# A change to a kernel

A Trainium2 kernel in raw Bass. Each change is traced through the code before it is run; then its result is given, and at the end why.

## The inputs

From the reference program:

~~~python
kernel_name = 'mk_hybrid_d1_jaxref_r4_1c4de5'
~~~

The reference program's inputs, by name, type and shape:

~~~text
L0_attn_a_x: float32 [1, 2048, 512]
L0_attn_a_w_project: float32 [1536, 512]
L0_attn_a_w_out: float32 [512, 512]
L0_attn_b_time_decay: float32 [512]
L0_attn_b_time_first: float32 [512]
L0_attn_b_time_mix_k: float32 [1, 1, 512]
L0_attn_b_time_mix_v: float32 [1, 1, 512]
L0_attn_b_time_mix_r: float32 [1, 1, 512]
L0_attn_b_key_w: float32 [512, 512]
L0_attn_b_value_w: float32 [512, 512]
L0_attn_b_receptance_w: float32 [512, 512]
L0_attn_b_output_w: float32 [512, 512]
L0_ffn_gate_w: float32 [512, 32]
L0_ffn_w_gate: float32 [32, 512, 352]
L0_ffn_w_up: float32 [32, 512, 352]
L0_ffn_w_down: float32 [32, 352, 512]
L0_ffn_sw_gate: float32 [512, 704]
L0_ffn_sw_up: float32 [512, 704]
L0_ffn_sw_down: float32 [704, 512]
~~~

## The kernel

This version passes the check below. Parts that the changes do not touch are left out, as marked.

~~~python
import math
from contextlib import ExitStack
import numpy as np
import concourse.bass as bass
from concourse import mybir
F32 = mybir.dt.float32
F32R = mybir.dt.float32r
BF16 = mybir.dt.bfloat16
I32 = mybir.dt.int32
U32 = mybir.dt.uint32
ALU = mybir.AluOpType
ACT = mybir.ActivationFunctionType
# ... lines 13 to 15 left out
D = 512
KD = D // P
NT = T // P
BT = 4
NB = NT // BT
BW = BT * P
# ... lines 22 to 28 left out
        self.eng, self.sem, self.n = eng, sem, 0
# ... lines 30 to 34 left out
    def link(self, instruction):
        self.step(instruction)
        self.wait()
# ... lines 38 to 40 left out
    def sem(self, name):
        self.sems.append(self.nc.alloc_semaphore(name=name))
        return self.sems[-1]
# ... lines 44 to 53 left out
class Norm:
    def __init__(self, k, name, scope, n_blocks=NB, stats=None):
# ... lines 56 to 61 left out
        self.half = scope.enter_context(nc.sbuf_tensor(f"{name}_half", [P, n_blocks, BT], F32))
# ... lines 63 to 65 left out
    def vector_stats(self, chain, b, x, tile_loaded=None):
        v = chain.eng
        for t in range(BT):
            if tile_loaded is not None:
                v.wait_ge(tile_loaded[t], 16)
            chain.step(v.bn_stats(self.stats[:, b, t, :], x[:, t, :]))
# ... lines 72 to 79 left out
    def vector_rstd(self, chain, b):
        v = chain.eng
        v.wait_ge(self.std_ready, b + 1)
        chain.link(v.reciprocal(self.r0[:, b, :], self.std[:, b, :]))
        chain.link(v.tensor_tensor(self.half[:, b, :], self.r0[:, b, :], self.r0[:, b, :], ALU.mult))
        chain.link(v.tensor_tensor(self.half[:, b, :], self.half[:, b, :], self.var[:, b, :], ALU.mult))
        chain.link(v.tensor_scalar(self.half[:, b, :], self.half[:, b, :], -0.5, 1.5, ALU.mult, ALU.add))
        chain.link(v.tensor_tensor(self.rstd[:, b, :], self.r0[:, b, :], self.half[:, b, :], ALU.mult))
# ... lines 88 to 90 left out
def make_identity(pool, ident, blank_sem, done_sem):
    pool.memset(ident, 0.0).then_inc(blank_sem, 1)
    pool.wait_ge(blank_sem, 1)
    pool.affine_select(out=ident, in_=ident, compare_op=ALU.not_equal, fill=1.0, base=0,
                       pattern=[[-1, P]], channel_multiplier=1).then_inc(done_sem, 1)
def stage_qkv(k, x, wqkv, ident, values, qk_hi, qk_lo):
    nc = k.nc
    with ExitStack() as s:
        def sb(name, shape, dt=F32):
            return s.enter_context(nc.sbuf_tensor(name, shape, dt))
# ... lines 101 to 133 left out
        part = lambda i: slice(i * D, (i + 1) * D)
        quarter = lambda g: slice(g * P, (g + 1) * P)
        k.clear_past()
        with nc.Block() as block:
# ... lines 138 to 163 left out
            def _(pool):
                make_identity(pool, ident, blank, ident_ready)
            @block.scalar
            def _(act):
                def high_rows(b, c):
# ... lines 169 to 172 left out
                    act.activation(xT_hi[:, b % 2, c, :], p_turn[:, n % 2, :], ACT.Copy).then_inc(xT_hi_ready, 1)
                def high_quarter(g):
                    act.wait_ge(w_first[g], 16)
                    act.activation(w_hi[:, :, quarter(g)], raw(0)[:, :, quarter(g)], ACT.Copy).then_inc(w_first_hi, 1)
                def high_weights(i):
                    act.wait_ge(w_loaded, 16 * i)
                    act.activation(w_hi[:, :, part(i)], raw(i), ACT.Copy).then_inc(w_hi_ready, 1)
# ... lines 180 to 188 left out
                for b in range(NB):
                    if 1 <= b < NB - 1:
                        norm.scalar_root(act, b + 1)
                    for i in range(PER):
# ... lines 193 to 200 left out
                        if i < NQK:
# ... lines 202 to 204 left out
                            act.activation(hi[:, q % NS, :], p_mm[:, n % 4, :], ACT.Copy).then_inc(hi_ready, 1)
                        else:
                            t = b * BT + i - NQK
                            act.activation(values[:, t, :], p_mm[:, n % 4, :], ACT.Copy).then_inc(v_ready, 1)
# ... lines 209 to 254 left out
            def _(pe):
                def turn(b, c):
# ... lines 257 to 261 left out
                    for t in range(BT):
                        m = pe.transpose(p_turn[:, n % 2, t * P:(t + 1) * P], x_in[:, b * BT + t, c * P:(c + 1) * P], ident)
# ... lines 264 to 267 left out
                for b in range(NB):
                    if b >= 1:
                        pe.wait_ge(xT_lo_ready, (b + 1) * KD)
                    for i in range(PER):
# ... lines 272 to 284 left out
                        for p, (c, xs, ws) in enumerate(parts):
# ... lines 286 to 297 left out
def stage_attention(k, ident, values, qk_hi, qk_lo, shift_rows, heads_out, x, resid, wo):
# ... lines 299 to 307 left out
    last_step = [m for m, (j, kt) in enumerate(steps) if kt == (j + 1) * BT - 1]
    NSTEP = len(steps)
    DIAGONAL = [m for m, (j, kt) in enumerate(steps) if kt >= j * BT]
# ... lines 311 to 334 left out
    fill_at = {(kind, m, x if kind == "row" else 0): at for at, (kind, m, x) in enumerate(fill_order)}
    pair_at = {(kind, m, x if kind == "row" else 0): at for at, (kind, m, x) in enumerate(pair_order)}
    STRIDE = -(-(len(pair_order) - 1) // NRING) * NRING
    with ExitStack() as s:
        def sb(name, shape, dt=F32):
            return s.enter_context(nc.sbuf_tensor(name, shape, dt))
# ... lines 341 to 355 left out
        p_out = s.enter_context(nc.psum_tensor("b_p_out", [P, BW], F32))
# ... lines 357 to 399 left out
        def bank(kind, m, x=0, filling=False):
            return (fill_at if filling else pair_at)[kind, m, x] % NRING
        def load_first(eng, stack, offset, j):
            at = slice(j * BW, (j + 1) * BW)
# ... lines 404 to 408 left out
        with nc.Block() as block:
# ... lines 410 to 440 left out
            def _(sp):
                def load_stacks(n, i):
                    for h in range(HPAIR):
                        for part, (q, kk) in enumerate(((qk_hi, qk_hi), (qk_hi, qk_lo), (qk_lo, qk_hi))):
                            dst = slice(part * HD, (part + 1) * HD)
# ... lines 446 to 456 left out
                def pair(n, i, next_loads):
# ... lines 458 to 470 left out
                    else:
                        sp.wait_ge(v_ready, NPAIR)
                        sp.dma_start(values[:, 0:KD, :], wo).then_inc(wo_loaded, 16)
                        for b in range(NB):
                            sp.dma_start(resid[:, place_of(b):place_of(b) + BT, :], rows(x)[:, b * BT:(b + 1) * BT, :]).then_inc(x_loaded, 16)
# ... lines 476 to 485 left out
            def _(act):
# ... lines 487 to 489 left out
                def copy_shift(n, j, ring):
# ... lines 491 to 494 left out
                    act.activation(shift_t[:], p_ring[0:2 * NMAX, ring, 0:P], ACT.Copy).then_inc(shift_copied, 1)
                def copy_out(n, j):
                    act.wait_ge(probs_free, n * NSTEP + last_step[j] + 1 + NPROB)
                    act.activation(out_t[:, j % 2, :], p_out[:], ACT.Copy).then_inc(out_free, 1)
# ... lines 499 to 522 left out
            def _(v):
# ... lines 524 to 545 left out
                def block_out(n, j, ring):
# ... lines 547 to 551 left out
                    v.reciprocal(recip[:], turned_out[:, :, :, HD:HD + 1]).then_inc(recip_ready, 1)
# ... lines 553 to 579 left out
            def _(pe):
# ... lines 581 to 613 left out
                def turn_shift(n, j, ring):
                    pe.wait_ge(shift_ready, n * NB + j + 1)
                    pe.transpose(p_ring[:, ring, 0:P], shift[:].rearrange("p a t -> p (a t)"), ident).then_inc(shift_turned, 1)
# ... lines 617 to 627 left out
                def products(n, i, m):
# ... lines 629 to 638 left out
                    for h in range(HPAIR):
                        mm = pe.matmul(p_out[h * HV:(h + 1) * HV, d:BW], v_pair[i][:, kt, h, :], probs[:, m % NPROB, h, 0:BW - d],
                                       start=(kt == 0), stop=(m in last_step))
                    mm.then_inc(probs_free, 1)
                def turn_out(n, j, ring):
                    pe.wait_ge(out_free, n * NB + j + 1)
                    for t in range(BT):
                        mm = pe.transpose(p_ring[:, ring, t * P:(t + 1) * P], out_t[:, j % 2, t * P:(t + 1) * P], ident)
                    mm.then_inc(out_turned, 1)
                def pair(n, i, next_loads):
                    if is_first(n):
                        for at, (kind, m, x) in enumerate(fill_order):
# ... lines 651 to 692 left out
def stage_attn_out(k, w, ident, heads, resid, row_stats):
    nc = k.nc
    with ExitStack() as s:
        def sb(name, shape, dt=F32):
            return s.enter_context(nc.sbuf_tensor(name, shape, dt))
# ... lines 698 to 707 left out
        with nc.Block() as block:
            @block.scalar
            def _(act):
                def high_heads(t):
# ... lines 712 to 714 left out
                    act.activation(heads_hi[:, t % 2, :, :], p_turn[:, t % 2, :, :], ACT.Copy).then_inc(hi_ready, 1)
                act.activation(w_hi[:], w, ACT.Copy).then_inc(w_hi_ready, 1)
# ... lines 717 to 719 left out
            def _(v):
# ... lines 721 to 723 left out
                def add_rows(t):
                    place = place_of(t // BT) + t % BT
                    v.wait_ge(product, t + 1)
                    v.tensor_tensor(resid[:, place, :], p_mm[:, t % 2, :], resid[:, place, :], ALU.add).then_inc(added, 1)
                    v.wait_ge(added, t + 1)
                    v.bn_stats(row_stats[:, t // BT, t % BT, :], resid[:, place, :]).then_inc(stats_ready, 1)
# ... lines 730 to 737 left out
            def _(pe):
                def turn(t):
                    if t >= 2:
                        pe.wait_ge(lo_ready, t - 1)
                    for c in range(KD):
                        m = pe.transpose(p_turn[:, t % 2, c, :], heads[:, t, c * P:(c + 1) * P], ident)
# ... lines 744 to 783 left out
def place_of(b):
    return ORDER.index(b) * BT
# ... lines 786 to 807 left out
class Dispatch:
    def __init__(self, k, scope, name):
        def sb(what, shape, dt):
            return scope.enter_context(k.nc.sbuf_tensor(f"{name}_{what}", shape, dt))
# ... lines 812 to 820 left out
def stage_router(k, name, ident, resid, row_stats, gate_w, shared_up, shared_down, xn_rows, acc_rows, disp, first, weights):
# ... lines 822 to 825 left out
    with ExitStack() as s:
        def sb(what, shape, dt=F32):
            return s.enter_context(nc.sbuf_tensor(f"{name}_{what}", shape, dt))
# ... lines 829 to 842 left out
        top = sb("top", [P, NT, 8])
# ... lines 844 to 869 left out
        with nc.sbuf_tensor(f"{name}_xT_f1", [P, KD, BW], F32) as xT_f[1]:
# ... lines 871 to 889 left out
        norm = Norm(k, f"{name}_norm", s, stats=row_stats)
        with nc.sbuf_tensor(f"{name}_xT_f0", [P, KD, BW], F32) as xT_f[0]:
            pass
        wdown_hi = sb("wdown_hi", [P, NF, D], F32R)
        with nc.sbuf_tensor(f"{name}_wdown", [P, NF, D], F32) as wdown:
# ... lines 895 to 902 left out
        with ExitStack() as early:
            def sb_early(what, shape, dt=F32):
                return early.enter_context(nc.sbuf_tensor(f"{name}_{what}", shape, dt))
# ... lines 906 to 919 left out
        def sem(what):
            return k.sem(f"{name}_{what}")
# ... lines 922 to 929 left out
        top_ready, exp_ready, weights_ready, weights_stored = sem("top_ready"), sem("exp_ready"), sem("weights_ready"), sem("weights_stored")
# ... lines 931 to 941 left out
        FIRST = [slice(0, PIECE), slice(PIECE, WORDS)]
# ... lines 943 to 953 left out
        UP_HALF = [slice(0, NF * P), slice(NF * P, NG * P)]
        k.clear_past()
        with nc.Block() as block:
            @block.sync
            def _(sp):
# ... lines 959 to 965 left out
                for b in range(NB):
                    sp.wait_ge(normed, (b + 1) * BT)
                    sp.dma_start(xn_out[:, b * BT:(b + 1) * BT, :], xn[:, b % 2 * BT:(b % 2 + 1) * BT, :]).then_inc(xn_stored[b % 2], 16)
                    if b == 1:
                        sp.dma_start(wdown[:, 0:FULL, :], shared_down[0:FULL * P, :].rearrange("(c p) d -> p c d", p=P)).then_inc(down_loaded, 16)
                        for half in (slice(0, TAIL), slice(TAIL, P)):
                            sp.dma_start(wdown[half, FULL, :], shared_down[FULL * P:SM, :]).then_inc(down_loaded, 16)
# ... lines 973 to 1045 left out
            def _(act):
                def copy_block(b):
                    for c in range(KD):
# ... lines 1049 to 1051 left out
                        act.activation(xT_f[b % 2][:, c, :], turn_banks[c], ACT.Copy).then_inc(xTf_ready, 1)
                def copy_logits(b):
# ... lines 1054 to 1056 left out
                    act.activation(logits_t[:, b % 2, :], p_mm[:, 2 + b % 2, :], ACT.Copy).then_inc(logits_t_ready, 1)
                def high_rows(i):
                    for c in range(KD):
                        act.wait_ge(group_done, i * PER + c + 1)
                        act.activation(xT_hi[:, c, :], p_mm[:, (i * PER + c) % 4, :], ACT.Copy).then_inc(xT_hi_ready, 1)
# ... lines 1062 to 1070 left out
                def high_hidden(i, f):
# ... lines 1072 to 1076 left out
                    act.activation(hidden_hi[0:z, f, :], h[0:z, m % 2, :], ACT.Copy).then_inc(hidden_hi_ready, 1)
                def high_shared(i):
                    act.wait_ge(up_loaded[i], 16)
                    act.activation(wup_hi[:, :, UP_HALF[i]], wup[i][:], ACT.Copy).then_inc(up_hi_ready, 1)
# ... lines 1081 to 1091 left out
                for c in range(KD):
                    act.wait_ge(xTf_ready, ORDER[0] * KD + c + 1)
                    act.activation(xT_hi[:, c, :], xT_f[ORDER[0] % 2][:, c, :], ACT.Copy).then_inc(xT_hi_ready, 1)
# ... lines 1095 to 1098 left out
                act.activation(wdown_hi[:], wdown[:], ACT.Copy).then_inc(down_hi_ready, 1)
                act.wait_ge(turned_logits, NB)
                act.wait_ge(up_lo_ready, 2)
                for i in range(NB):
                    if i >= 1:
                        high_rows(i)
                    for f in range(NF):
# ... lines 1106 to 1108 left out
                        if i == NB - 1 and f in (3, 4):
                            act.wait_ge(first_loaded, 16)
                            act.wait_ge(group_done, i * PER + KD)
                            act.activation(first.hi[:, FIRST[f - 3]], first.raw[:, FIRST[f - 3]], ACT.Copy).then_inc(first_hi_ready, 1)
# ... lines 1113 to 1117 left out
                act.activation(first.hi[:, WORDS:WORDS + PIECE], first.raw[:, WORDS:WORDS + PIECE], ACT.Copy).then_inc(first_hi_ready, 1)
                for t in range(2):
                    act.wait_ge(first_turned, t + 1)
                    act.activation(first.rows_hi[:, t, :, :], p_mm[:, t, :].rearrange("p (c w) -> p c w", c=KD), ACT.Copy).then_inc(first_rows_hi_ready, 1)
            @block.vector
            def _(v):
# ... lines 1124 to 1138 left out
                def add_rows(n):
# ... lines 1140 to 1144 left out
                    v.tensor_tensor(acc[:, n % 2, :], down_banks[n % 2], resid[:, n, :], ALU.add).then_inc(acc_ready, 1)
# ... lines 1146 to 1161 left out
                chain.link(v.reciprocal(norm.r0[:], norm.std[:]))
                chain.link(v.tensor_tensor(norm.half[:], norm.r0[:], norm.r0[:], ALU.mult))
                chain.link(v.tensor_tensor(norm.half[:], norm.half[:], norm.var[:], ALU.mult))
                chain.link(v.tensor_scalar(norm.half[:], norm.half[:], -0.5, 1.5, ALU.mult, ALU.add))
                chain.link(v.tensor_tensor(norm.rstd[:], norm.r0[:], norm.half[:], ALU.mult))
                for b in range(NB):
# ... lines 1168 to 1170 left out
                    for t in range(BT):
                        norm.vector_normalize(v, b, t, xn[:, b % 2 * BT + t, :], resid[:, place_of(b) + t, :]).then_inc(normed, 1)
# ... lines 1173 to 1198 left out
                for t in range(NT):
                    v.max(top[:, t, :], masked[:, t, :]).then_inc(top_ready, 1)
                v.wait_ge(top_ready, NT)
                for t in range(NT):
                    chain.step(v.max_index(top_id[:, t, :], top[:, t, :], masked[:, t, :]))
# ... lines 1204 to 1277 left out
                chain.link(v.reciprocal(weight[:], weight[:]))
                chain.link(v.tensor_tensor(weight[:].rearrange("p t e -> p (t e)"), weight[:].rearrange("p t e -> p (t e)"), taken_b[:], ALU.mult))
                chain.link(v.tensor_reduce(weight_sum[:], weight[:], AX.X, ALU.add))
                chain.link(v.reciprocal(weight_sum[:], weight_sum[:]))
                v.tensor_tensor(weight[:], weight[:], weight_sum[:].unsqueeze(2).to_broadcast([P, NT, E]), ALU.mult).then_inc(weights_ready, 1)
                def read_columns(first, outs):
                    v.wait_ge(column_row_ready, first + 1)
                    for n, out in enumerate(outs):
                        v.tensor_copy(out[:], column_row[:, n * 2 * P:n * 2 * P + COLUMNS]).then_inc(column_row_read, 1)
                for i in range(1, NB):
# ... lines 1288 to 1291 left out
                    for f in range(NF):
# ... lines 1293 to 1328 left out
                        if (i, f) == (2, 2):
# ... lines 1330 to 1333 left out
                            chain.link(v.tensor_tensor(diagonal[0:E, 0, :], total[0:E, :], ident[0:E, 0:E], ALU.mult))
                            chain.link(v.memset(ended[0:E, 0, E - 1:E], float(COLUMNS)))
                            chain.link(v.tensor_tensor(diagonal[0:E, 1, :], ended[0:E, 0, :], ident[0:E, 0:E], ALU.mult))
# ... lines 1337 to 1359 left out
            def _(pe):
                def turn_early(b):
                    pe.wait_ge(normed, (b + 1) * BT)
                    for c in range(KD):
                        if b >= 1:
                            pe.wait_ge(xTf_ready, (b - 1) * KD + c + 1)
                        for t in range(BT):
                            m = pe.transpose(turn_banks[c][:, t * P:(t + 1) * P], xn[:, b % 2 * BT + t, c * P:(c + 1) * P], ident)
# ... lines 1368 to 1394 left out
                def turn(i):
# ... lines 1396 to 1398 left out
                    for c in range(KD):
                        q = i * PER + c
                        wait_bank(q)
                        for t in range(BT):
                            m = pe.transpose(p_mm[:, q % 4, t * P:(t + 1) * P], xn[:, slot * BT + t, c * P:(c + 1) * P], ident)
                        m.then_inc(group_done, 1)
                def up(i):
                    pe.wait_ge(xT_lo_ready, (i + 1) * KD)
                    for g in range(NG):
# ... lines 1408 to 1412 left out
                        for n, (c, ws, xs) in enumerate(parts):
# ... lines 1414 to 1418 left out
                        if (i, g) == (2, 6):
                            pe.wait_ge(absent_ready, 1)
                            pe.wait_ge(column_row_read, 5)
                            pe.transpose(count_bank[0:E, 0:P], absent1[:], ident).then_inc(absent_turned, 1)
# ... lines 1423 to 1460 left out
                def turn_first(t):
                    pe.wait_ge(first_gathered[t], 16)
                    for c in range(KD):
                        m = pe.transpose(p_mm[:, t, c * P:(c + 1) * P], first.rows_in[:, t, c * P:(c + 1) * P], ident)
# ... lines 1465 to 1471 left out
                def column_rows(first):
                    pe.wait_ge(columns_ready, 2)
                    for n in range(2 if first < 2 else 1):
                        for half in range(2):
                            m = pe.matmul(column_row[:, (2 * n + half) * P:(2 * n + half + 1) * P], of_column[:, 2 * first + n, half:half + 1], ident, start=True, stop=True)
# ... lines 1477 to 1508 left out
def stage_experts(k, name, ident, weights, xn_rows, acc_rows, disp, first):
    nc = k.nc
    with ExitStack() as s:
        def sb(what, shape, dt=F32):
            return s.enter_context(nc.sbuf_tensor(f"{name}_{what}", shape, dt))
        NY = 3
# ... lines 1515 to 1522 left out
        y = sb("y", [P, NY, D])
# ... lines 1524 to 1528 left out
        def sem(what):
            return k.sem(f"{name}_{what}")
# ... lines 1531 to 1536 left out
        tiles_done, y_ready, y_free, added = sem("tiles_done"), sem("y_ready"), sem("y_free"), sem("added")
# ... lines 1538 to 1540 left out
        SECOND = [slice(WORDS, WORDS + PIECE), slice(WORDS + PIECE, 2 * WORDS)]
# ... lines 1542 to 1551 left out
        with nc.Block() as block:
# ... lines 1553 to 1568 left out
            def _(pool):
# ... lines 1570 to 1574 left out
                def add(t, i, n):
                    pool.wait_ge(ids_out_ready, t + 1)
                    pool.sem_inc(add_order, 1)
                    pool.wait_ge(y_ready, t + 1)
# ... lines 1579 to 1586 left out
                pool.sem_inc(y_free, NY - 1)
# ... lines 1588 to 1592 left out
                with pool.Fori(0, MAX_TURNS) as r:
                    with pool.If(r < n_turns):
                        for q in range(PER_TURN):
                            t = in_turn(r, q)
                            add(t - 1, (1 + q) % NROWS, (1 + q) % NY)
# ... lines 1598 to 1607 left out
            def _(act):
                def copy_rows(t, i):
                    act.wait_ge(turned, t + 1)
                    act.activation(rows_hi[:, i, :, :], p_turn[:], ACT.Copy).then_inc(rows_hi_ready, 1)
# ... lines 1612 to 1617 left out
                def split_next(t, loads, source, place):
# ... lines 1619 to 1625 left out
                    act.activation(hi[:, bass.ds(place, PIECE)], raw[:, bass.ds(source, PIECE)], ACT.Copy).then_inc(split_hi_ready, 1)
                def copy_hidden(t, i):
                    act.wait_ge(hidden_turned, t + 1)
                    act.activation(hidden_hi[:, i, :, :], p_hid[:], ACT.Copy).then_inc(hidden_hi_ready, 1)
                def scale_y(t, i, n, slot):
# ... lines 1631 to 1634 left out
                    act.activation(y[:, n, :], p_y[:, i, :], ACT.Copy, scale=weight).then_inc(y_ready, 1)
# ... lines 1636 to 1639 left out
                act.activation(hi[:, SECOND[1]], raw[:, SECOND[1]], ACT.Copy).then_inc(split_hi_ready, 1)
# ... lines 1641 to 1649 left out
                with act.Fori(0, MAX_TURNS) as r:
                    with act.If(r < n_turns):
                        for q in range(PER_TURN):
# ... lines 1653 to 1656 left out
                            scale_y(t - 1, 1 - i, (1 + q) % NY, (1 + q) % NROWS)
# ... lines 1658 to 1713 left out
            def _(pe):
                def turn_rows(n, i, count):
                    if count is not None:
                        pe.wait_ge(gathered[n], count * 16)
                    for c in range(KD):
                        m = pe.transpose(p_turn[:, c, :], rows_in[:, n, c * P:(c + 1) * P], ident)
                    m.then_inc(turned, 1)
                def up(t, i, at):
                    pe.wait_ge(split_done, 2 if isinstance(t, int) else t + 2)
                    pe.wait_ge(rows_lo_ready, t + 1)
                    for g, p_g in enumerate((p_gate, p_up)):
# ... lines 1725 to 1730 left out
                def turn_hidden(t, i):
                    pe.wait_ge(hidden_ready, t + 1)
                    for c in range(MC):
                        m = pe.transpose(p_hid[:, c, :], hidden[:, i, c * P:(c + 1) * P], ident)
# ... lines 1735 to 1773 left out
def stage_rwkv(k, ident, x_rows, mixes, decay, first, w_kvr, w_out, half_rows, resid, row_stats):
    nc = k.nc
    K_, V_, R_ = range(3)
    PP_, BB_, AA_ = range(3)
    UNITS = NB * KD
    NV, NY = 3, 4
    with ExitStack() as s:
        def sb(what, shape, dt=F32):
            return s.enter_context(nc.sbuf_tensor(f"r_{what}", shape, dt))
# ... lines 1783 to 1795 left out
        vv = sb("v", [P, NV, BW])
        er = sb("er", [P, NV, BW])
        delta = sb("delta", [P, 2, BW])
        kt = sb("kt", [P, 2, 2, BW])
        e = sb("e", [P, NV, 2, BW])
        ev = sb("ev", [P, 2, BW])
        top = sb("top", [P, 2, BW])
        below = sb("below", [P, BW])
        y = sb("y", [P, NY, BW])
        state = sb("state", [P, 3, KD, BW + 1])
        x_add = sb("x_add", [P, BT, D])
        norm = Norm(k, "r_norm", s)
        p_turn = s.enter_context(nc.psum_tensor("r_p_turn", [P, BW], F32))
        p_mm = s.enter_context(nc.psum_tensor("r_p_mm", [P, 3, BW], F32))
        p_out = s.enter_context(nc.psum_tensor("r_p_out", [P, BT, D], F32))
        def sem(what):
            return k.sem(f"r_{what}")
        x_first = [sem(f"x_first{t}") for t in range(BT)]
        x_loaded = [sem(f"x_loaded{i}") for i in range(2)]
        w_loaded = [sem(f"w_loaded{j}") for j in range(3)]
        vec_loaded, wo_loaded = sem("vec_loaded"), sem("wo_loaded")
        steps, act_steps, pool_steps = sem("vector_steps"), sem("scalar_steps"), sem("pool_steps")
        w_exp, vec_ready = sem("w_exp"), sem("vec_ready")
        normed, turned, xT_ready = sem("normed"), sem("turned"), sem("xT_ready")
# ... lines 1820 to 1826 stand in the diff
        STORED = NB // 2
        assert sorted(ORDER[:STORED]) == list(range(STORED, NB))
        def shifted_of(b, j):
            return y if (b, j) == (1, V_) else shifted
        k.clear_past()
        with nc.Block() as block:
            @block.sync
            def _(sp):
                for t in range(BT):
                    sp.dma_start(xn[:, 0, t, :], x_tiles[:, t, :]).then_inc(x_first[t], 16)
                sp.dma_start(mix[:], mixes).then_inc(vec_loaded, 16)
                sp.dma_start(w[:], decay).then_inc(vec_loaded, 16)
                sp.dma_start(u[:], first).then_inc(vec_loaded, 16)
                for j in range(3):
                    sp.dma_start(wkvr[:, j, :, :], w_kvr[:, j, :, :]).then_inc(w_loaded[j], 16)
                sp.dma_start(xn[:, 1, :, :], x_tiles[:, BT:2 * BT, :]).then_inc(x_loaded[1], 16)
                sp.dma_start(wo[:], w_out).then_inc(wo_loaded, 16)
                for t in range(BT):
                    sp.dma_start(x_add[:, t, :], x_tiles[:, t, :]).then_inc(x_add_loaded[t], 16)
                for b in range(2, NB):
                    sp.wait_ge(turned, (b - 1) * BT)
                    sp.dma_start(xn[:, b % 2, :, :], x_tiles[:, b * BT:(b + 1) * BT, :]).then_inc(x_loaded[b % 2], 16)
                for b in range(NB - 1):
                    for t in range(BT):
                        sp.wait_ge(out_added, b * BT + t + 1)
                        if b < STORED:
                            sp.dma_start(half_tiles[:, b * BT + t, :], x_add[:, t, :]).then_inc(out_stored[t], 16)
                    for t in range(BT):
                        if b < STORED:
                            sp.wait_ge(out_stored[t], 16 * (b + 1))
                        sp.dma_start(x_add[:, t, :], x_tiles[:, (b + 1) * BT + t, :]).then_inc(x_add_loaded[t], 16)
                    if b == STORED - 1:
                        sp.wait_ge(product, (NB - 1) * KD * 3)
                        sp.wait_ge(mixed_ready, 3 * NB)
                        for half in range(STORED):
                            sp.dma_start(resid[:, place_of(half):place_of(half) + BT, :], half_tiles[:, half * BT:(half + 1) * BT, :]).then_inc(resid_loaded, 16)
                sp.wait_ge(resid_loaded, 16 * STORED)
            @block.gpsimd
            def _(pool):
                chain = Chain(pool, pool_steps)
                def fraction_top(n):
                    c = n % KD
                    pool.wait_ge(e_ready, n + 1)
                    chain.step(pool.tensor_tensor(vv[:, n % NV, :], e[:, n % NV, 1, :], vv[:, n % NV, :], ALU.mult))
                    pool.wait_ge(scans_done, 2 * (n + 1))
                    if n >= 2:
                        pool.wait_ge(y_ready, n - 1)
                    chain.step(pool.tensor_tensor(top[:, n % 2, :], e[:, n % NV, 0, :], state[:, AA_, c, 0:BW], ALU.mult))
                    chain.wait()
                    pool.tensor_tensor(top[:, n % 2, :], top[:, n % 2, :], vv[:, n % NV, :], ALU.add).then_inc(top_ready, 1)
                for n in range(UNITS):
                    if n >= 2:
                        pool.wait_ge(division_begun, n - 1)
                    pool.wait_ge(kt_ready, n + 1)
                    pool.wait_ge(copied, 3 * n + V_ + 1)
                    if n >= 2:
                        pool.wait_ge(scans_done, 2 * (n - 1))
                    chain.link(pool.tensor_tensor(ev[:, n % 2, :], kt[:, n % 2, 1, :], vv[:, n % NV, :], ALU.mult))
                    pool.sem_inc(ev_ready, 1)
# ... lines 1886 to 1892 stand in the diff
                chain = Chain(act, act_steps)
                def copy_rows(b, t):
                    if t == 0 and b >= 1:
                        act.wait_ge(scaled, 3 * KD + (b - 1) * 6 * KD)
                        act.wait_ge(mixed_ready, 3)
                        chain.link(act.activation(xT[:, :, 0:1], xT[:, :, BW:BW + 1], ACT.Copy))
                    act.wait_ge(turned, b * BT + t + 1)
                    src = p_out[:, t, :] if b == 0 else p_turn[:]
                    act.activation(xT[:, :, 1 + t * P:1 + (t + 1) * P], src.rearrange("p (c t) -> p c t", c=KD), ACT.Copy).then_inc(xT_ready, 1)
                def scale_rows(b, j):
                    act.wait_ge(xT_ready, (b + 1) * BT)
                    if b >= 2:
                        act.wait_ge(product, (b - 1) * KD * 3)
                    for c in range(KD):
                        act.activation(mixed[:, b % 2, j, c, :], xT[:, c, 1:BW + 1], ACT.Copy, scale=mix[:, j, c:c + 1]).then_inc(scaled, 1)
                def scale_shifted(b, j):
                    into = shifted_of(b, j)
                    if (b, j) == (1, R_):
                        act.wait_ge(mixed_ready, 4)
                    elif b >= 2:
                        act.wait_ge(mixed_ready, b * 3 + j)
                    for c in range(KD):
                        act.activation(into[:, c, :], xT[:, c, 0:BW], ACT.Copy, scale=mix1[:, j, c:c + 1]).then_inc(scaled, 1)
                def copy_product(n, j):
                    act.wait_ge(product, 3 * n + j + 1)
                    if j == K_:
                        if n >= 2:
                            act.wait_ge(delta_ready, n - 1)
                        act.activation(kk[:, n % 2, :], p_mm[:, j, :], ACT.Copy).then_inc(copied, 1)
                    elif j == V_:
                        if n >= NV:
                            act.wait_ge(top_ready, n - NV + 1)
                        act.activation(vv[:, n % NV, :], p_mm[:, j, :], ACT.Copy).then_inc(copied, 1)
                    else:
                        if n >= NV:
                            act.wait_ge(y_ready, n - NV + 1)
                        act.activation(er[:, n % NV, :], p_mm[:, j, :], ACT.Exp, scale=-1.0).then_inc(copied, 1)
                def keep_take(n):
                    c = n % KD
                    act.wait_ge(delta_ready, n + 1)
                    if n >= 2:
                        act.wait_ge(scans_done, 2 * (n - 1))
# ... lines 1935 to 1937 left out
                def past_now(n):
                    c = n % KD
                    if n >= NV:
                        act.wait_ge(y_ready, n - NV + 1)
                    chain.step(act.activation(e[:, n % NV, 0, :], delta[:, n % 2, :], ACT.Relu, bias=u[:, c:c + 1]))
                    chain.link(act.activation(e[:, n % NV, 1, :], delta[:, n % 2, :], ACT.Relu, bias=u_neg[:, c:c + 1], scale=-1.0))
                    act.activation(e[:, n % NV, :, :], e[:, n % NV, :, :], ACT.Exp, scale=-1.0).then_inc(e_ready, 1)
# ... lines 1945 to 1953 left out
                for n in range(UNITS):
# ... lines 1955 to 1957 left out
                    if n == 2:
                        scale_shifted(1, K_)
                    elif ahead and c >= 2:
                        scale_rows(b + 1, c - 1)
                    elif ahead and n >= 1:
                        copy_rows(b + 1, 2 * c)
                    keep_take(n)
                    if n == 0:
                        copy_rows(1, 0)
                    copy_product(n, V_)
                    if ahead and c < 2:
                        copy_rows(b + 1, 2 * c + 1)
                    if n == 2:
                        scale_rows(1, V_)
                    if ahead and c == 1 and b >= 1:
                        scale_rows(b + 1, K_)
                    if ahead and c >= 1 and n != 1:
                        scale_shifted(b + 1, c - 1)
                    past_now(n)
                    copy_product(n, R_)
                    if n == 1:
# ... lines 1979 to 1984 stand in the diff
                def normalize(b):
                    norm.vector_rstd(chain, b)
                    for t in range(BT):
                        norm.vector_normalize(v, b, t, xn[:, b % 2, t, :], xn[:, b % 2, t, :]).then_inc(normed, 1)
                def stats(b):
                    v.wait_ge(x_loaded[b % 2], 16 * (b // 2 + b % 2))
                    norm.vector_stats(chain, b, xn[:, b % 2, :, :])
                def finish_mix(b, j):
                    if b == 0:
                        for c in range(KD):
                            v.wait_ge(scaled, j * KD + c + 1)
                            chain.step(v.scalar_tensor_tensor(mixed[:, 0, j, c, :], xT[:, c, 0:BW], mix1[:, j, c:c + 1], mixed[:, 0, j, c, :], ALU.mult, ALU.add))
                        chain.wait()
                        v.sem_inc(mixed_ready, 1)
                    else:
                        v.wait_ge(scaled, 3 * KD + ((b - 1) * 3 + j + 1) * 2 * KD)
                        v.tensor_tensor(mixed[:, b % 2, j, :, :], mixed[:, b % 2, j, :, :], shifted_of(b, j)[:], ALU.add).then_inc(mixed_ready, 1)
                def advance_peak(n):
                    c = n % KD
                    v.wait_ge(copied, 3 * n + K_ + 1)
                    chain.link(v.tensor_tensor_scan(state[:, PP_, c, 1:BW + 1], w[:, c:c + 1].to_broadcast([P, BW]), kk[:, n % 2, :], state[:, PP_, c, 0:1], ALU.add, ALU.max))
                    if n >= 2:
                        v.wait_ge(e_ready, n - 1)
                    v.tensor_tensor(delta[:, n % 2, :], kk[:, n % 2, :], state[:, PP_, c, 0:BW], ALU.subtract).then_inc(delta_ready, 1)
                def sums(n):
                    c = n % KD
                    v.wait_ge(kt_ready, n + 1)
                    v.tensor_tensor_scan(state[:, BB_, c, 1:BW + 1], kt[:, n % 2, 0, :], kt[:, n % 2, 1, :], state[:, BB_, c, 0:1], ALU.mult, ALU.add).then_inc(scans_done, 1)
                    v.wait_ge(ev_ready, n + 1)
                    v.tensor_tensor_scan(state[:, AA_, c, 1:BW + 1], kt[:, n % 2, 0, :], ev[:, n % 2, :], state[:, AA_, c, 0:1], ALU.mult, ALU.add).then_inc(scans_done, 1)
                def divide(n):
                    c = n % KD
                    v.wait_ge(scans_done, 2 * n + 1)
                    v.wait_ge(e_ready, n + 1)
                    chain.link(v.tensor_tensor(below[:], e[:, n % NV, 0, :], state[:, BB_, c, 0:BW], ALU.mult))
                    chain.link(v.tensor_tensor(below[:], below[:], e[:, n % NV, 1, :], ALU.add))
                    v.wait_ge(copied, 3 * n + R_ + 1)
# ... lines 2022 to 2027 stand in the diff
                    v.wait_ge(top_ready, n + 1)
                    if n >= NY:
                        v.wait_ge(y_used, n - NY + 1)
                    v.tensor_tensor(y[:, n % NY, :], top[:, n % 2, :], below[:], ALU.mult).then_inc(y_ready, 1)
                    v.wait_ge(y_ready, n + 1)
                    if n + KD < UNITS:
                        v.wait_ge(scans_done, 2 * n + 2)
                        v.wait_ge(delta_ready, n + 1)
                        chain.link(v.tensor_copy(state[:, :, c, 0:1], state[:, :, c, BW:BW + 1]))
                def add_out(b):
                    for t in range(BT):
                        if t < BT - 1:
# ... lines 2040 to 2051 stand in the diff
                    for t in range(BT):
                        v.bn_stats(row_stats[:, b, t, :], resid[:, place_of(b) + t, :]).then_inc(row_stats_ready, 1)
                chain.step(v.memset(xT[:, :, 0:1], 0.0))
                chain.step(v.memset(state[:, PP_, :, 0:1], NEG))
                chain.link(v.memset(state[:, BB_:AA_ + 1, :, 0:1], 0.0))
                for t in range(BT):
                    v.wait_ge(x_first[t], 16)
                    chain.step(v.bn_stats(norm.stats[:, 0, t, :], xn[:, 0, t, :]))
                chain.wait()
                for t in range(BT):
                    chain.step(v.bn_aggr(norm.mean_var[:, 0, t, :], norm.stats[:, 0, t, :]))
                chain.wait()
                v.tensor_scalar(norm.var[:, 0, :], norm.mean_var[:, 0, :, 1], EPS, None, ALU.add).then_inc(norm.var_ready, 1)
                normalize(0)
                v.wait_ge(w_exp, 1)
                v.wait_ge(vec_loaded, 48)
                v.tensor_scalar(mix1[:], mix[:], -1.0, 1.0, ALU.mult, ALU.add).then_inc(vec_ready, 1)
                v.tensor_scalar(w[:], w_neg[:], -1.0, None, ALU.mult).then_inc(vec_ready, 1)
                v.tensor_scalar(u_neg[:], u[:], -1.0, None, ALU.mult).then_inc(vec_ready, 1)
                v.wait_ge(vec_ready, 3)
                v.wait_ge(xT_ready, BT)
                finish_mix(0, K_)
# ... lines 2074 to 2080 stand in the diff
                    if n < UNITS:
                        advance_peak(n)
                    if n == 0:
                        normalize(1)
                    if n == 3:
                        finish_mix(1, V_)
                        v.wait_ge(mixed_ready, 3 + V_ + 1)
                    if n >= 3:
                        quotients(n - 3)
                    if c == 3 and 1 <= b < NB:
                        add_out(b - 1)
                    if n < UNITS and b + 2 < NB and c == 1:
# ... lines 2093 to 2107 stand in the diff
                def turn(b, t):
                    pe.wait_ge(normed, b * BT + t + 1)
                    if b * BT + t > BT:
                        pe.wait_ge(xT_ready, b * BT + t)
                    dst = p_out[:, t, :] if b == 0 else p_turn[:]
                    for c in range(KD):
                        m = pe.transpose(dst[:, c * P:(c + 1) * P], xn[:, b % 2, t, c * P:(c + 1) * P], ident)
                    m.then_inc(turned, 1)
                def project(n, j):
                    b, c = n // KD, n % KD
                    if b == 0 and c == 0:
                        pe.wait_ge(w_loaded[j], 16)
                    if c == 0:
                        pe.wait_ge(mixed_ready, b * 3 + j + 1)
                    if n >= 1:
                        pe.wait_ge(copied, 3 * (n - 1) + j + 1)
                    for kc in range(KD):
                        m = pe.matmul(p_mm[:, j, :], wkvr[:, j, kc, c * P:(c + 1) * P], mixed[:, b % 2, j, kc, :], start=(kc == 0), stop=(kc == KD - 1))
                    m.then_inc(product, 1)
                def output(n):
                    b, c = n // KD, n % KD
# ... lines 2129 to 2136 stand in the diff
                        if t == BT - 1:
                            m.then_inc(y_used, 1)
                        elif c == KD - 1:
                            m.then_inc(out_ready, 1)
                for t in range(BT):
                    turn(0, t)
                for n in range(UNITS):
                    b, c = n // KD, n % KD
                    project(n, K_)
                    if b + 1 < NB and c < 2 and n >= 1:
                        turn(b + 1, 2 * c)
                    project(n, V_)
                    if b + 1 < NB and c < 2 and n >= 1:
                        turn(b + 1, 2 * c + 1)
                    project(n, R_)
                    if n == 0:
                        turn(1, 0)
# ... lines 2154 to 2161 stand in the diff
    a = {n: np.asarray(inputs["L0_ffn_" + n]) for n in ("gate_w", "w_gate", "w_up", "w_down", "sw_gate", "sw_up", "sw_down")}
    pair = np.stack([a["w_gate"], a["w_up"]], 2)
    pair = pair.reshape(E, KD, P, 2 * M).transpose(0, 2, 1, 3)
    down = np.pad(a["w_down"], ((0, 0), (0, MC * P - M), (0, 0)))
    down = down.reshape(E, MC, P, D).transpose(0, 2, 1, 3).reshape(E, P, MC * D)
    whole = np.stack([a["sw_gate"][:, :FULL * P].reshape(D, FULL, P), a["sw_up"][:, :FULL * P].reshape(D, FULL, P)], 2)
    shared = np.concatenate([whole.reshape(D, 2 * FULL * P), a["sw_gate"][:, FULL * P:], a["sw_up"][:, FULL * P:]], 1)
    return {
        "gate_w": on_partitions(a["gate_w"]),
        "sup": on_partitions(shared),
        "sdown": np.ascontiguousarray(a["sw_down"]),
        "experts": np.ascontiguousarray(np.concatenate([pair.reshape(E, P, UP), down], 2)),
    }
def lay_rwkv(inputs):
    a = {n: np.asarray(inputs["L0_attn_b_" + n]) for n in
         ("time_decay", "time_first", "time_mix_k", "time_mix_v", "time_mix_r", "key_w", "value_w", "receptance_w", "output_w")}
    column = lambda v: v.reshape(KD, P).T
    return {
        "mixes": np.ascontiguousarray(np.stack([column(a["time_mix_" + n]) for n in "kvr"], 1)),
        "decay": np.ascontiguousarray(column(a["time_decay"])),
        "first": np.ascontiguousarray(column(a["time_first"])),
# ... lines 2183 to 2187 left out
def build(nc, x, w_project, w_attn_out, gate_w, shared_up, shared_down, expert_weights,
          mixes, decay, first, w_kvr, w_rwkv_out, out):
    x2, out2 = x.rearrange("b t d -> (b t) d"), out.rearrange("b t d -> (b t) d")
    with ExitStack() as ctx:
# ... lines 2192 to 2194 left out
        ident = ctx.enter_context(nc.sbuf_tensor("ident", [P, P], F32))[:]
        row_stats = ctx.enter_context(nc.sbuf_tensor("row_stats", [P, NB, BT, 6], F32))[:]
        def resid_at():
            return -(-nc.sbuf_base // 32) * 32
        def layer(n, fill, acc_rows):
            xn_rows = k.dram(f"xn_rows{n}", [ROWS, D + E])
            with ExitStack() as s:
                disp = Dispatch(k, s, f"disp{n}")
                first = FirstExpert(k, s, f"first{n}")
                with ExitStack() as r:
                    k.resid_at = resid_at()
                    resid = r.enter_context(nc.sbuf_tensor(f"resid{n}", [P, NT, D], F32))
                    if n == 2:
                        assert k.resid_at == filled_at
                        resid = filled
                    fill(resid)
                    stage_router(k, f"f{n}", ident, resid, row_stats, gate_w, shared_up, shared_down, xn_rows, acc_rows, disp, first, expert_weights)
                    k.end_stage()
                stage_experts(k, f"g{n}", ident, expert_weights, xn_rows, acc_rows, disp, first)
                k.end_stage()
        def attention(resid):
            with ExitStack() as s:
                values = s.enter_context(nc.sbuf_tensor("values", [P, NT, D], F32))
                stage_qkv(k, x2, w_project, ident, values, qk_hi, qk_lo)
                k.end_stage()
                heads = s.enter_context(nc.sbuf_tensor("heads", [P, NT, D], F32))
                stage_attention(k, ident, values, qk_hi, qk_lo, shift_rows, heads, x2, resid, w_attn_out)
                k.end_stage()
                stage_attn_out(k, values[:, 0:KD, :], ident, heads, resid, row_stats)
# ... lines 2224 to 2228 left out
        stage_rwkv(k, ident, mixed_rows, mixes, decay, first, w_kvr, w_rwkv_out, k.dram("half_rows", [T // 2, D]), filled, row_stats)
        k.end_stage()
        layer(2, lambda resid: None, out2)
# ... lines 2232 to 2256 left out
~~~

## The check

Each version is built for the chip and then run in the instruction-level simulator with its race detector on. The run must end, and the outputs must be finite and agree with the reference within bounds. A version can fail by a data race, a semaphore race, a deadlock, NaN or inf, wrong values, a read of memory that it has not written, or a refusal by the build. The simulator fills memory that was never written with NaN and refuses most reads of bytes that still belong to an earlier tile.

## Change 1, to the kernel above

~~~diff
--- before.py
+++ after.py
@@ -1820,7 +1820,8 @@
         scaled, mixed_ready, product, copied = sem("scaled"), sem("mixed_ready"), sem("product"), sem("copied")
         delta_ready, kt_ready, e_ready, ev_ready = sem("delta_ready"), sem("kt_ready"), sem("e_ready"), sem("ev_ready")
         scans_done, top_ready, y_ready, y_used, out_ready, out_added = sem("scans_done"), sem("top_ready"), sem("y_ready"), sem("y_used"), sem("out_ready"), sem("out_added")
-        division_begun = sem("division_begun")
+        division_begun, last_half = sem("division_begun"), sem("last_half")
+        HALVES = [slice(0, BW // 2), slice(BW // 2, BW)]
         x_add_loaded = [sem(f"x_add_loaded{t}") for t in range(BT)]
         out_stored, resid_loaded, row_stats_ready = [sem(f"out_stored{t}") for t in range(BT)], sem("resid_loaded"), sem("row_stats_ready")
         x_tiles, half_tiles = rows(x_rows), rows(half_rows)
@@ -1886,7 +1887,7 @@
                     if n >= 2:
                         fraction_top(n - 2)
                 for n in range(UNITS - 2, UNITS):
-                    pool.wait_ge(division_begun, n + 1)
+                    pool.wait_ge(division_begun, n)
                     fraction_top(n)
             @block.scalar
             def _(act):
@@ -1979,6 +1980,12 @@
                         scale_rows(1, K_)
                     if b + 2 < NB and c == 2:
                         norm.scalar_root(act, b + 2)
+                for t in range(BT):
+                    if t < BT - 1:
+                        act.wait_ge(out_ready, (NB - 1) * (BT - 1) + t + 1)
+                    else:
+                        act.wait_ge(y_used, NB * KD)
+                    act.activation(resid[:, place_of(NB - 1) + t, :], p_out[:, t, :], ACT.Copy).then_inc(out_added, 1)
             @block.vector
             def _(v):
                 chain = Chain(v, steps)
@@ -2022,6 +2029,19 @@
                     chain.link(v.scalar_tensor_tensor(below[:], er[:, n % NV, :], 1.0, below[:], ALU.add, ALU.mult))
                     v.sem_inc(division_begun, 1)
                     chain.step(v.reciprocal(below[:], below[:]))
+                def divide_last(n):
+                    c = n % KD
+                    v.wait_ge(scans_done, 2 * n + 1)
+                    v.wait_ge(e_ready, n + 1)
+                    chain.link(v.tensor_tensor(below[:], e[:, n % NV, 0, :], state[:, BB_, c, 0:BW], ALU.mult))
+                    chain.link(v.tensor_tensor(below[:], below[:], e[:, n % NV, 1, :], ALU.add))
+                    v.wait_ge(copied, 3 * n + R_ + 1)
+                    chain.link(v.scalar_tensor_tensor(below[:], er[:, n % NV, :], 1.0, below[:], ALU.add, ALU.mult))
+                    v.wait_ge(top_ready, n + 1)
+                    v.wait_ge(y_used, n - NY + 1)
+                    for h, half in enumerate(HALVES):
+                        chain.link(v.reciprocal(below[:, half], below[:, half]))
+                        v.tensor_tensor(y[:, n % NY, half], top[:, n % 2, half], below[:, half], ALU.mult).then_inc(last_half if h == 0 else y_ready, 1)
                 def quotients(n):
                     c = n % KD
                     chain.wait()
@@ -2040,12 +2060,13 @@
                             v.wait_ge(out_ready, b * (BT - 1) + t + 1)
                         else:
                             v.wait_ge(y_used, (b + 1) * KD)
-                        v.wait_ge(x_add_loaded[t], 16 * (b + 1))
-                        into = x_add[:, t, :] if b < STORED else resid[:, place_of(b) + t, :]
-                        v.tensor_tensor(into, p_out[:, t, :], x_add[:, t, :], ALU.add).then_inc(out_added, 1)
                         if b == NB - 1:
                             v.wait_ge(out_added, b * BT + t + 1)
                             v.bn_stats(row_stats[:, b, t, :], resid[:, place_of(b) + t, :]).then_inc(row_stats_ready, 1)
+                        else:
+                            v.wait_ge(x_add_loaded[t], 16 * (b + 1))
+                            into = x_add[:, t, :] if b < STORED else resid[:, place_of(b) + t, :]
+                            v.tensor_tensor(into, p_out[:, t, :], x_add[:, t, :], ALU.add).then_inc(out_added, 1)
                 def row_statistics(b):
                     if b < STORED:
                         v.wait_ge(resid_loaded, 16 * STORED)
@@ -2074,7 +2095,7 @@
                 stats(1)
                 finish_mix(0, V_)
                 finish_mix(0, R_)
-                for n in range(UNITS + 3):
+                for n in range(UNITS + 2):
                     b, c = n // KD, n % KD
                     if 1 <= n <= UNITS:
                         sums(n - 1)
@@ -2093,15 +2114,18 @@
                         stats(b + 2)
                     if n < UNITS and b + 2 < NB and c == 3:
                         normalize(b + 2)
-                    if 2 <= n < UNITS + 2:
+                    if 2 <= n <= UNITS:
                         divide(n - 2)
-                    if UNITS - 2 <= n <= UNITS:
+                    if UNITS - 2 <= n < UNITS:
                         row_statistics(n - (UNITS - 2))
+                    if n == UNITS - 1:
+                        row_statistics(2)
                     if n < UNITS:
                         if n == 2:
                             finish_mix(1, K_)
                         elif b + 1 < NB and c >= 1 and n != 1:
                             finish_mix(b + 1, c - 1)
+                divide_last(UNITS - 1)
                 add_out(NB - 1)
             @block.tensor
             def _(pe):
@@ -2129,8 +2153,11 @@
                     if n == 0:
                         pe.wait_ge(wo_loaded, 16)
                         pe.wait_ge(xT_ready, BT)
-                    pe.wait_ge(y_ready, n + 1)
+                    if n < UNITS - 1:
+                        pe.wait_ge(y_ready, n + 1)
                     for t in range(BT):
+                        if n == UNITS - 1 and t % (BT // 2) == 0:
+                            pe.wait_ge(*((last_half, 1) if t == 0 else (y_ready, n + 1)))
                         if c == 0 and b >= 1:
                             pe.wait_ge(out_added, (b - 1) * BT + t + 1)
                         m = pe.matmul(p_out[:, t, :], y[:, n % NY, t * P:(t + 1) * P], wo[:, c, :], start=(c == 0), stop=(c == KD - 1))
@@ -2154,8 +2181,12 @@
                         turn(1, 1)
                     if n >= 3:
                         output(n - 3)
-                for n in range(UNITS - 3, UNITS):
-                    output(n)
+                output(UNITS - 3)
+                for t in range(BT):
+                    pe.wait_ge(x_add_loaded[t], 16 * NB)
+                    pe.matmul(p_out[:, t, :], ident, x_add[:, t, :], start=False, stop=False)
+                output(UNITS - 2)
+                output(UNITS - 1)
 def on_partitions(w):
     return np.ascontiguousarray(w.reshape(-1, P, w.shape[-1]).transpose(1, 0, 2))
 def lay_ffn(inputs):
~~~

### Trace

1. Hunks, in order.
- H1 adds semaphore `last_half` and `HALVES` (two halves of `BW`).
- H2: the pool tail waits `division_begun >= n` instead of `n + 1`.
- H3: ScalarE copies `p_out[:, t, :]` into `resid[:, place_of(NB - 1) + t, :]` and increments `out_added`. It waits on `out_ready` or `y_used`.
- H4: new `divide_last` touches `below`, `y`, `top`, `last_half` and `y_ready`, and does not increment `division_begun`.
- H5: `add_out(NB - 1)` keeps only `bn_stats`.
- H6: the vector loop runs to `UNITS + 1`.
- H7: `divide` is called for units 0 to `UNITS - 2`, `row_statistics(2)` moves to `n == UNITS - 1`, and `divide_last` follows the loop.
- H8: `output(UNITS - 1)` waits per half.
- H9: four identity matmuls add `x_add` into `p_out` between `output(UNITS - 3)` and `output(UNITS - 2)`.

2. Numbers. KD = 4, BT = 4, BW = 512. The definition of `T` is left out. The old code calls `row_statistics` for 0, 1, 2 and covers `NB - 1` in `add_out`, which gives NB = 4. Then UNITS = 16, STORED = 2, NV = 3, NY = 4. `p_out` is [P, 4, 512] fp32, one bank per t.

3. Vector loop coverage. n runs 0..17. `sums` covers 0..15. `divide` at n = 2..16 covers units 0..14, so `division_begun` ends at 15. `quotients` at n = 3..17 covers 0..14. `divide_last(15)` supplies the sixteenth `y_ready`. `add_out(b - 1)` runs at n = 7, 11, 15. The final totals are `y_ready` 16 and `last_half` 1.

4. H2. Can the pool tail be met, and what does it lose? Unit 14 waits `division_begun >= 14` (from `divide(13)` at n = 15), and unit 15 waits `>= 15` (from `divide(14)` at n = 16). Both are reached. The data waits remain inside `fraction_top`: `e_ready >= n + 1`, `scans_done >= 2 * (n + 1)`, `y_ready >= n - 1`. For unit 15, `y_ready >= 14` frees `top[:, 1]` from `quotients(13)` at n = 16, and `scans_done >= 32` comes from `sums(15)` at n = 16. `vv[:, 0]` was written under `copied >= 47`, which the main loop waited on. `quotients(14)` at n = 17 needs `top_ready >= 15`, which needs only n = 15 work. No cycle forms.

5. `divide_last(15)` against `divide` plus `quotients`. It writes `below`. The last reader is `quotients(14)`, which ends in `v.wait_ge(y_ready, n + 1)`, so the overwrite is ordered. The slots are `e[:, 0]`, `er[:, 0]`, `top[:, 1]`, `y[:, 3]` and `state[:, BB_, 3]`, with waits `scans_done >= 31`, `e_ready >= 16`, `copied >= 48`, `top_ready >= 16` and `y_used >= 12`. Each reciprocal is linked before its product. The second reciprocal writes columns 256..511, while the first product reads 0..255. The state carry is skipped for unit 15 in both versions, since `n + KD < UNITS` is false.

6. H8. In `output(15)`, t = 0 waits `last_half >= 1` and t = 0, 1 read `y` columns 0..255. Then t = 2 waits `y_ready >= 16` and t = 2, 3 read columns 256..511. The halves match. The `y_used >= 12` wait is met by `output(11)`, long before.

7. H9, operands and accumulation. `ident` is [P, P] F32 and `x_add[:, t, :]` is [P, 512] F32 in SBUF, so the product is `x_add` itself, one bank wide. `output(12)` (c = 0) runs in the main loop at n = 15 with `start=True`, followed by `output(13)`, the identity matmuls, 14, and 15 with `stop`. The Trainium skill, PSUM — Partial Sum Buffer, states that a matmul without the first flag adds where the written bit is set. `output(12)` sets every column of all four banks, so the residual is added. No other group opens in those banks: `turn` uses `p_out` only for b = 0.

8. H9, the wait. `x_add_loaded[t]` gets 16 at the start and 16 for each b = 0, 1, 2, making 64 = `16 * NB`. Each semaphore has one load in flight, gated by `out_added`. The last load carries tile `3 * BT + t` and needs `out_added >= 9..12`, from `add_out(2)` at n = 15. That call needs `out_ready >= 9` and `y_used >= 12` from `output(11)`, which precedes the wait on PE. Does the sync queue stall earlier? At b = 1 it waits `product >= 36` and `mixed_ready >= 12`, both met before PE's tail. Nothing writes `x_add` after this load.

9. Does VectorE reach `add_out(2)` without PE's tail? `quotients(12)` at n = 15 waits `y_used >= 9`, and `quotients(14)` waits `y_used >= 11`. All come from outputs issued before H9, so the order holds.

10. H3, counts and PSUM. `out_ready` gains 3 per block at c = 3, so 10, 11, 12 come from `output(15)` t = 0..2, and `y_used >= 16` comes from t = 3. ScalarE reads bank t while PE writes later banks, which are different banks. VectorE's last `p_out` read is `add_out(2)`. The ScalarE increments 13..16 follow `output(12)`, which waited `out_added >= 9..12`, so the count is unambiguous. One engine makes 13..16, and `bn_stats` waits `out_added >= 13 + t`. The copy is fp32 PSUM to SBUF, which is legal.

11. H3, the write into `resid`. `resid` is a second name, `filled`, over addresses that this stage's buffers may share. The reload waits `product >= 36` and `mixed_ready >= 12` suggest such sharing for the stored halves. The allocation lines are left out. The old write to the same bytes came from VectorE after `out_ready >= 10 + t`, and the new one has the same waits. Through `output(15)` it follows `last_half` and, by PE order, every `project`. For t = 0, 1 it is no longer behind the second half of unit 15, which touches `below`, `top` and `y`. The assertion puts blocks 2, 3 first in `ORDER`, at the low end of `resid`, and those three buffers are declared late. The printed lines show no overlap.

12. `row_statistics(2)` at n = 15. It reads `resid` rows that `add_out(2)` wrote on the same engine in the same trip. Is there a wait between them? The Trainium skill, VectorE: DVE Perf Modes, warns that a same-engine read after write needs a semaphore. The printed head shows `if b < STORED: v.wait_ge(resid_loaded, 16 * STORED)`. Lines between that and the loop fall beyond the hunk's context, and by the numbering (2040 to 2051) two lines there are unseen. Independently, `divide(13)` sits between them with `chain.link` waits. Also, `row_statistics(0)` at n = 14 and `row_statistics(1)` at n = 15 are unmoved. In the old code the printed order from `add_out(2)` had no `out_added` wait on VectorE other than in those unseen lines. The indirect path there ran through `quotients(13)`, whose `y_used >= 10` predates `out_added >= 9`, so it gave no ordering either. The move therefore removes no ordering wait specific to `out_added`.

13. Weighing. The counts close, no cycle appears, and the accumulation includes the residual exactly once. The riskiest new access is ScalarE's write into `resid`, ordered by `act.wait_ge(out_ready, (NB - 1) * (BT - 1) + t + 1)` and `act.wait_ge(y_used, NB * KD)`. The earlier `row_statistics(2)` is the next risk, and it is separated from its writer by the linked steps of `divide(13)`. The forecast is a pass.

Verdict before the run: it passes the check (chance of passing: 80 in 100).

### Result

The version passed the check. It also gave the right result on a Trainium2 chip.

## Why change 1 passed

A near version failed with a data race:

~~~text
PsumBankConflict: PSUM bank conflict (core 0): Activation READ(r_p_out) and the earlier DVE READ(r_p_out) both use PSUM bank 4, partitions 0-31, and nothing orders them: the earlier instruction is DVE instruction #2675 and engine Activation is only synchronized with DVE instructions through #2672.
Prior Instruction I-13749 : DVE BNStats wait:S[r_out_ready]>=10 out=[dt.float32@row_stats_set+72:[[96, 128], [1, 6]]] in=[dt.float32@r_p_out_set:[[2048, 128], [1, 512]]]  update:S[r_row_stats_ready]++1
[cut]
~~~

From that version to this one:

~~~diff
--- before.py
+++ after.py
@@ -2062,5 +2062,6 @@
                             v.wait_ge(y_used, (b + 1) * KD)
                         if b == NB - 1:
-                            v.bn_stats(row_stats[:, b, t, :], p_out[:, t, :]).then_inc(row_stats_ready, 1)
+                            v.wait_ge(out_added, b * BT + t + 1)
+                            v.bn_stats(row_stats[:, b, t, :], resid[:, place_of(b) + t, :]).then_inc(row_stats_ready, 1)
                         else:
                             v.wait_ge(x_add_loaded[t], 16 * (b + 1))
~~~

The place most likely to break is the evacuation of `p_out` for block 3, which the change hands to ScalarE. Both engines wake on the same counts: `out_ready` 10 to 12, then `y_used` 16. The Trainium skill, PSUM — Partial Sum Buffer, states that two engines on one bank and quadrant collide even when both only read. The message applies the same rule.

In this version only ScalarE reads `p_out` for block 3. VectorE takes `bn_stats` from `resid` in SBUF, behind `v.wait_ge(out_added, b * BT + t + 1)`, counts 13 to 16, which ScalarE's copies raise. VectorE's last `p_out` reads, in `add_out(2)`, raise `out_added` to 9 to 12. `output(12)` waits on those counts, so they precede the copies.

The near version pointed `bn_stats` at `p_out[:, t, :]` and had no such wait. I-13749 is that read for t = 0: it waits on `r_out_ready>=10` and writes `row_stats_set+72`, which is 3 × 4 × 6. The Activation read is likely ScalarE's copy of tile 0, released by the same count. Bank 4 is likely the first bank of `p_out`, after one bank of `p_turn` and three of `p_mm`. A shared wait on TensorE orders neither reader against the other. No chip run of the near version is shown.

The trace in hindsight. Step 10 decided it: VectorE's last `p_out` read is `add_out(2)`, and `bn_stats` waits for `out_added` 13 to 16.

Step 12 is false in "two lines there are unseen". The hunk prints all 12 lines, so none is unseen and `row_statistics(2)` has no `out_added` wait. What separates it from `add_out(2)` is the `chain.link` waits of `divide(13)`, which the step also named. The step's "so it gave no ordering either" is also wrong by that measure: in the old code `quotients(13)` waited `y_ready >= 14` on its own product, issued after `add_out(2)`.

Step 2 inferred NB = 4 with `T` left out; the row length 96 = 4 × 4 × 6 in the message confirms it. Step 11 rested on left-out allocation lines, and its "the new one has the same waits" passes over `x_add_loaded[t]`, a wait of the old write that now reaches ScalarE only through TensorE. The clean run settles the doubts of steps 11 and 12 for the race detector.

To carry over. When a change moves a PSUM evacuation to another engine, list every reader of each bank and check that readers on ScalarE and VectorE are ordered against each other, not merely behind the same TensorE count. Two reads of one bank and quadrant by different engines collide when nothing orders them.
